# A change to a kernel

A Trainium2 kernel in Tile for eight cores. Each change is traced through the code before it is run; then its result is given, and at the end why.

## The inputs

From the reference program:

~~~python
kernel_name = 'mk_flamingo_gated_d1_seqx_r4_a6f72b'
~~~

The reference program's inputs, by name, type and shape, before any split over the cores:

~~~text
x: bfloat16 [4, 512, 512]
ctx_512: bfloat16 [4, 512, 128]
g_xattn: bfloat16 [1]
g_ffn: bfloat16 [1]
L0_xattn_W_k: bfloat16 [128, 128]
L0_xattn_b_k: bfloat16 [128]
L0_xattn_ln_gamma: bfloat16 [512]
L0_xattn_ln_beta: bfloat16 [512]
L0_ffn_gate_weight: bfloat16 [8, 512]
L0_ffn_w_gate: bfloat16 [8, 352, 512]
L0_ffn_w_up: bfloat16 [8, 352, 512]
L0_ffn_w_down: bfloat16 [8, 512, 352]
L0_ffn_sw_gate: bfloat16 [704, 512]
L0_ffn_sw_up: bfloat16 [704, 512]
L0_ffn_sw_down: bfloat16 [512, 704]
~~~

## The kernel

This version passes the check below.

~~~python
from concourse import bass, mybir
from concourse.libnrt import (
    PhysicalAddress,
    get_dma_mask_from_physical,
    logical_to_physical_core_id,
)
F32 = mybir.dt.float32
BF = mybir.dt.bfloat16
I32 = mybir.dt.int32
ALU = mybir.AluOpType
ACTF = mybir.ActivationFunctionType
AX = mybir.AxisListType
C8 = ("core_a", "core_b", "hbm")
E, CAP = 8, 128
ROUND = 128
FT = (128, 128, 96)
S512 = 512 ** -0.5
def input_shard_spec():
    return {
        "x": (("core_a", "core_b"), "hbm", None),
        "ctx_512": (("core_a", "core_b"), None, None),
        "L0_ffn_w_gate": (C8, None, None),
        "L0_ffn_w_up": (C8, None, None),
        "L0_ffn_w_down": (C8, None, None),
        "L0_ffn_sw_gate": ("hbm", ("core_a", "core_b")),
        "L0_ffn_sw_up": ("hbm", ("core_a", "core_b")),
        "L0_ffn_sw_down": (("core_a", "core_b"), "hbm"),
    }
def flat(ap):
    n = len(ap.shape) - 1
    names = " ".join("abcd"[:n])
    return ap.rearrange(f"p {names} -> p ({names})") if n > 1 else ap
def flat8(ap):
    n = len(ap.shape) - 2
    names = " ".join("abcd"[:n])
    return ap.rearrange(f"p r {names} -> p r ({names})") if n > 1 else ap
def kernel(tc, ins, outs):
    with tc.sbuf_pool(name="sb", bufs=1) as sb, tc.psum_pool(name="pm", bufs=1) as pmm, tc.manual_schedule():
        body(tc, ins, outs[0], sb, pmm)
def body(tc, ins, out, sb, pmm):
    nc = tc.nc
    V, S, G, PE, SP = nc.vector, nc.scalar, nc.gpsimd, nc.tensor, nc.sync
    def tile(shape, dt, name):
        return sb.tile(shape, dt, name=name)
    mm = [pmm.tile([128, 512], F32, name=f"mm{i}") for i in range(5)]
    tw = pmm.tile([128, 512], F32, name="tw")
    acc = [pmm.tile([128, 512], F32, name=f"acc{i}") for i in range(2)]
    turn = [0]
    def bank():
        turn[0] += 1
        return mm[turn[0] % 5]
    def bf(t):
        return t[:].bitcast(BF)
    x_sb = tile([128, 2, 512], BF, "x_sb")
    ctx_sb = tile([128, 4, 128], BF, "ctx_sb")
    w_sb = tile([128, 128], BF, "w_sb")
    gb = tile([1, 2, 512], BF, "gb")
    gx = tile([128, 2], BF, "gx")
    gw_sb = tile([8, 512], BF, "gw_sb")
    sg_sb = tile([88, 4, 128], BF, "sg_sb")
    su_sb = tile([88, 4, 128], BF, "su_sb")
    sd_sb = tile([128, 352], BF, "sd_sb")
    wg_sb = tile([128, 3, 512], BF, "wg_sb")
    wu_sb = tile([128, 3, 512], BF, "wu_sb")
    wd_sb = tile([128, 4, 352], BF, "wd_sb")
    SP.dma_start(out=ctx_sb[:], in_=ins["ctx_512"][0].rearrange("(p m) c -> p m c", m=4))
    SP.dma_start(out=x_sb[:], in_=ins["x"][0].rearrange("(i p) h -> p i h", p=128))
    SP.dma_start(out=sg_sb[:], in_=ins["L0_ffn_sw_gate"].rearrange("(p m) h -> p m h", m=4))
    SP.dma_start(out=su_sb[:], in_=ins["L0_ffn_sw_up"].rearrange("(p m) h -> p m h", m=4))
    SP.dma_start(out=gb[:, 0, :], in_=ins["L0_xattn_ln_gamma"][:].unsqueeze(0))
    SP.dma_start(out=gb[:, 1, :], in_=ins["L0_xattn_ln_beta"][:].unsqueeze(0))
    SP.dma_start(out=sd_sb[:], in_=ins["L0_ffn_sw_down"][:, :])
    for m in range(3):
        for dst, nm in ((wg_sb, "L0_ffn_w_gate"), (wu_sb, "L0_ffn_w_up")):
            SP.dma_start(out=dst[0:FT[m], m, :], in_=ins[nm][0, 128 * m:128 * m + FT[m], :])
    SP.dma_start(out=wd_sb[:], in_=ins["L0_ffn_w_down"][0].rearrange("(c p) f -> p c f", p=128))
    ident = tile([128, 128], BF, "ident")
    onesm = tile([128, 128], BF, "onesm")
    ones1 = tile([128, 128], BF, "ones1")
    neg1 = tile([1, 128], BF, "neg1")
    nhalf = tile([128, 1], F32, "nhalf")
    warm = tile([128, 1], F32, "warm")
    nonem = tile([128, 1], BF, "nonem")
    utri = tile([128, 128], BF, "utri")
    iota = tile([128, 512], F32, "iota")
    iotab = tile([128, CAP], BF, "iotab")
    iotah = tile([128, 512], mybir.dt.float16, "iotah")
    gT = tile([128, 3, E * CAP], BF, "gT")
    yT = tile([128, 4, 512 + CAP], BF, "yT")
    xs = tile([128, 4, E * CAP], BF, "xs")
    mS = tile([128, 2, 352], BF, "mS")
    mSD = tile([128, 384], BF, "mSD")
    sb_su = tile([128, 3, 256], BF, "su")
    mG = [tile([128, 4, 2, fm], BF, f"mG{m}") for m, fm in enumerate(FT)]
    mD = [tile([128, 384], BF, f"mD{h}") for h in range(4)]
    aS = tile([128, 8, 2, 352], BF, "aS")
    aSD = tile([128, 8, 3, 128], BF, "aSD")
    aGt = [tile([128, 64 * fm + 128 - fm], BF, f"aG{m}") for m, fm in enumerate(FT)]
    aG = [t[:, 0:64 * fm].rearrange("p (r f) -> p r f", r=8) for t, fm in zip(aGt, FT)]
    aD = [tile([128, 8, 3, 128], BF, f"aD{h}") for h in range(4)]
    o_sb = tile([128, 4, 256], BF, "o_sb")
    o_all = tile([128, 4, 8, 256], BF, "o_all")
    V.memset(ident[:], 0.0)
    V.memset(nhalf[:], -0.5)
    V.memset(onesm[:], 1.0 / 512)
    V.memset(nonem[:], -1.0 / 512)
    V.memset(ones1[:], 1.0)
    V.memset(neg1[:], -1.0)
    V.memset(acc[0][96:128, 128:192], 0.0)
    V.memset(aGt[2][:, 64 * 96:], 0.0)
    for n in (3, 4, 1):
        V.memset(mm[n][:], 0.0)
    S.activation(warm[:], nhalf[:], ACTF.Exp)
    for n in (2, 0):
        S.activation(mm[n][:], nhalf[:, 0:1].to_broadcast([128, 512]), ACTF.Copy, scale=0.0)
    G.affine_select(out=ident[:], in_=ident[:], compare_op=ALU.not_equal, fill=1.0, base=0,
                    pattern=[[-1, 128]], channel_multiplier=1)
    G.dma_start(out=w_sb[:], in_=ins["L0_xattn_W_k"][:, :])
    G.dma_start(out=gx[:, 0:1], in_=ins["g_xattn"][:].unsqueeze(0).to_broadcast([128, 1]))
    G.dma_start(out=gx[:, 1:2], in_=ins["g_ffn"][:].unsqueeze(0).to_broadcast([128, 1]))
    G.dma_start(out=gw_sb[:], in_=ins["L0_ffn_gate_weight"][:, :])
    pieces = [(flat(mS[:]), flat8(aS[:]))] + [(flat(mG[m][:]), aG[m]) for m in range(3)] + \
        [(mD[h][:], flat8(aD[h][:])) for h in range(2)] + [(mSD[:], flat8(aSD[:]))] + \
        [(mD[h][:], flat8(aD[h][:])) for h in range(2, 4)]
    with tc.collective(replica_groups=[list(range(8))], shared_outs=[a for _, a in pieces] + [o_all[:]],
                       sems=len(pieces) + 6) as cc:
        def gather(n):
            m_, a_ = pieces[n]
            inc = cc.remote_dma_broadcast_einops(a_, m_, remote_sem=cc.sems[n], repeat="R p f -> S p R f")
            cc.wait_inc(cc.sems[n], inc, acquire=[a_])
        for _ in range(17):
            PE.matmul(acc[1][:, 0:128], onesm[:], ones1[:], start=True, stop=True)
        xT = tile([128, 4, 256], BF, "xT")
        p_x = [bf(bank()), bf(bank())]
        xv = x_sb[:].rearrange("p i (q m) -> p i m q", m=4)
        def x_T(u):
            for m in range(2):
                for i in range(2):
                    PE.transpose(p_x[u][:, m * 256 + i * 128:m * 256 + i * 128 + 128], xv[:, i, 2 * u + m, :], ident[:])
            S.copy(xT[:, 2 * u:2 * u + 2, :].rearrange("p a b -> p (a b)"), p_x[u][:, 0:512])
        p_mean = bank()
        for m in range(4):
            PE.matmul(p_mean[:, 128:129], ctx_sb[:, m, :], nonem[:], start=(m == 0), stop=(m == 3))
        for m in range(4):
            PE.matmul(p_mean[:, 0:128], onesm[:], ctx_sb[:, m, :], start=(m == 0), stop=(m == 3))
        cmean = tile([128, 129], F32, "cmean")
        V.tensor_copy(cmean[:], p_mean[:, 0:129])
        p_c = bf(bank())
        for m in range(4):
            PE.transpose(p_c[:, m * 128:(m + 1) * 128], ctx_sb[:, m, :], ident[:])
        ctxcT = tile([128, 512], BF, "ctxcT")
        S.activation(ctxcT[:].rearrange("c (p m) -> c m p", m=4), p_c[:, 0:512].rearrange("c (m p) -> c m p", m=4),
                     ACTF.Identity, bias=cmean[:, 128:129])
        ctxc = tile([128, 4, 128], BF, "ctxc")
        V.tensor_tensor(ctxc[:], ctx_sb[:], cmean[:, 0:128].unsqueeze(1).to_broadcast([128, 4, 128]), ALU.subtract)
        x_T(0)
        p_a = bank()
        PE.matmul(p_a[:, 0:128], w_sb[:], w_sb[:], start=True, stop=True)
        a_sb = tile([128, 128], BF, "a_sb")
        V.tensor_copy(a_sb[:], p_a[:, 0:128])
        st = [tile([128, 6], F32, f"st{i}") for i in range(2)]
        mv = [tile([128, 2], F32, f"mv{i}") for i in range(2)]
        epsb = [tile([128, 1], F32, f"epsb{i}") for i in range(2)]
        m2 = [tile([128, 1], F32, f"m2{i}") for i in range(2)]
        nb = [tile([128, 1], F32, f"nb{i}") for i in range(2)]
        V.bn_stats(st[0][:], x_sb[:, 0, :])
        x_T(1)
        p_u, p_ac = mm[0], acc[0]
        PE.matmul(p_ac[:], a_sb[:], ctxcT[:], start=True, stop=True)
        acT = tile([128, 512], BF, "acT")
        V.tensor_copy(acT[:], p_ac[:])
        p = bf(tw)
        for q, t in enumerate((sg_sb, su_sb)):
            for m in range(4):
                o = q * 352 + m * 88
                PE.transpose(p[:, o:o + 88], t[:, m, :], ident[0:88, 0:88])
        S.copy(mS[:].rearrange("c q (p m) -> c q m p", m=4), p[:, 0:704].rearrange("c (q m p) -> c q m p", q=2, m=4))
        gather(0)
        for m in range(4):
            PE.matmul(p_u[:, 0:256], ctxc[:, m, :], xT[:, m, :], start=(m == 0), stop=(m == 3))
        ngam, nbet = tile([128, 512], BF, "ngam"), mm[2]
        for q, t in enumerate((mm[1], nbet)):
            PE.matmul(t[:], neg1[:], gb[:, q, :], start=True, stop=True)
        uT = tile([128, 256], BF, "uT")
        S.copy(uT[:], p_u[:, 0:256])
        tg = tile([128, 2], F32, "tg")
        S.activation(tg[:], gx[:], ACTF.Tanh)
        tgx, tgf = tg[:, 0:1], tg[:, 1:2]
        V.bn_stats(st[1][:], x_sb[:, 1, :])
        for i in range(2):
            V.bn_aggr(mv[i][:], st[i][:])
        for i in range(2):
            V.tensor_scalar(epsb[i][:], mv[i][:, 1:2], 1e-5, 512e-6, ALU.add, ALU.mult)
        for i in range(2):
            V.scalar_tensor_tensor(m2[i][:], tgx, 1.0 / 512, mv[i][:, 0:1], ALU.mult, ALU.add)
        for i in range(2):
            V.tensor_scalar(nb[i][:], m2[i][:], -S512, None, ALU.mult)
        def gate_up_T(m, t):
            fm = FT[m]
            p = bf(t)
            for k in range(4):
                for q, w in enumerate((wg_sb, wu_sb)):
                    o = (k * 2 + q) * fm
                    PE.transpose(p[:, o:o + fm], w[0:fm, m, k * 128:(k + 1) * 128], ident[0:fm, 0:fm])
            return flat(mG[m][:]), p[:, 0:8 * fm]
        def down_T(src, dst, t, o):
            p = bf(t)
            for m, fm in enumerate(FT):
                PE.transpose(p[0:fm, o + m * 128:o + (m + 1) * 128], src[:, 128 * m:128 * m + fm], ident[:])
            return dst[:], p[:, o:o + 384]
        p_s = [mm[3], mm[4]]
        p_w = mm[0]
        turn[0] = 0
        def spin(n, t=p_w):
            for _ in range(n):
                PE.matmul(t[:], a_sb[:], acT[:], start=True, stop=True)
        for i in range(2):
            PE.matmul(p_s[i][:], uT[:, i * 128:(i + 1) * 128], acT[:], start=True, stop=True)
        dG = [gate_up_T(m, (acc[1], tw, acc[0])[m]) for m in range(3)]
        r, ssq = [], []
        for i in range(2):
            q_ = tile([128, 1], F32, f"ssq{i}")
            S.activation(xs[:, i, 0:512], p_s[i][:], ACTF.Square, scale=S512, accum_out=q_[:])
            ssq.append(q_)
            if i == 0:
                S.copy(ngam[:], mm[1][:])
        S.copy(*dG[0])
        for i in range(2):
            v = tile([128, 1], F32, f"v{i}")
            V.tensor_scalar(v[:], ssq[i][:], epsb[i][:], None, ALU.add)
            r_ = tile([128, 1], F32, f"r{i}")
            G.tensor_tensor(r_[:], v[:], nhalf[:], ALU.pow)
            r.append(r_)
        gather(1)
        G.affine_select(out=utri[:], in_=ones1[:], compare_op=ALU.is_gt, fill=0.0, base=0,
                        pattern=[[1, 128]], channel_multiplier=-1)
        G.iota(iota[:], pattern=[[1, 512]], base=0, channel_multiplier=0, allow_small_or_imprecise_dtypes=True)
        G.tensor_scalar_add(iotab[:], iota[:, 0:CAP], 1.0)
        G.tensor_copy(iotah[:], iota[:])
        zt = [tile([128, 512], F32, f"zt{i}") for i in range(2)]
        ex = [tile([128, 512], F32, f"ex{i}") for i in range(2)]
        x2 = tile([128, 2, 512], F32, "x2")
        xhi = tile([128, 2, 512], BF, "xhi")
        xlo = tile([128, 2, 512], BF, "xlo")
        xhT = tile([128, 4, 256], BF, "xhT")
        xlT = tile([128, 4, 256], BF, "xlT")
        nmx = [tile([128, 1], F32, f"mx{i}") for i in range(2)]
        sm = [tile([128, 1], F32, f"sm{i}") for i in range(2)]
        rs = [tile([128, 1], F32, f"rs{i}") for i in range(2)]
        var = [tile([128, 1], F32, f"var{i}") for i in range(2)]
        vv = [tile([128, 1], F32, f"vv{i}") for i in range(2)]
        r2 = [tile([128, 1], F32, f"r2{i}") for i in range(2)]
        nm = [tile([128, 1], F32, f"nm{i}") for i in range(2)]
        def logit(i):
            V.scalar_tensor_tensor(zt[i][:], p_s[i][:], r[i][:], ngam[:], ALU.mult, ALU.mult)
        def top(i):
            V.tensor_tensor_reduce(zt[i][:], zt[i][:], nbet[:], 1.0, 3.0e38, ALU.add, ALU.min, nmx[i][:])
            S.activation(ex[i][:], zt[i][:], ACTF.Exp, scale=-1.0, bias=nmx[i][:], accum_out=sm[i][:])
        def ratio(i):
            V.reciprocal(rs[i][:], sm[i][:])
            V.tensor_mul(rs[i][:], rs[i][:], tgx)
        def residual(i):
            V.scalar_tensor_tensor(x2[:, i, :], ex[i][:], rs[i][:], x_sb[:, i, :], ALU.mult, ALU.add)
        def square(i):
            S.activation(xs[:, 2 + i, 0:512], x2[:, i, :], ACTF.Square, scale=S512, bias=nb[i][:], accum_out=var[i][:])
        def rstd(i):
            V.tensor_scalar_add(vv[i][:], var[i][:], 1e-5)
            G.tensor_tensor(r2[i][:], vv[i][:], nhalf[:], ALU.pow)
        def norm(i):
            V.tensor_scalar(xhi[:, i, :], x2[:, i, :], m2[i][:], r2[i][:], ALU.subtract, ALU.mult)
        def norm32(i):
            S.activation(ex[i][:], x2[:, i, :], ACTF.Identity, scale=r2[i][:], bias=nm[i][:])
        def shift(i):
            V.scalar_tensor_tensor(nm[i][:], m2[i][:], -1.0, r2[i][:], ALU.mult, ALU.mult)
        p_h = [bf(bank()), bf(bank())]
        def xhi_T(i):
            for k in range(4):
                PE.transpose(p_h[i][:, k * 128:(k + 1) * 128], xhi[:, i, k * 128:(k + 1) * 128], ident[:])
        def xh_evac(i):
            (S.copy, V.tensor_copy)[i](xhT[:, :, i * 128:(i + 1) * 128],
                                       p_h[i][:, 0:512].rearrange("p (k t) -> p k t", k=4))
        logit(0)
        dD = [down_T(wd_sb[:, h, :], mD[h], acc[1], 384 * h) for h in range(2)]
        top(0)
        S.copy(*dG[1])
        S.copy(*dD[0])
        gather(2)
        logit(1)
        spin(10)
        dD += [down_T(wd_sb[:, 2 + h, :], mD[2 + h], tw, 384 * h) for h in range(2)]
        gwT = tile([128, 4, 8], BF, "gwT")
        p_g = bf(tw)[:, 1024 - 32:1024]
        for k in range(4):
            PE.transpose(p_g[:, k * 8:(k + 1) * 8], gw_sb[:, k * 128:(k + 1) * 128], ident[0:8, 0:8])
        spin(6)
        ratio(0)
        residual(0)
        square(0)
        top(1)
        rstd(0)
        S.copy(*dG[2])
        gather(3)
        S.copy(*dD[1])
        shift(0)
        norm(0)
        xhi_T(0)
        xh_evac(0)
        ratio(1)
        residual(1)
        square(1)
        spin(2)
        rstd(1)
        norm32(0)
        shift(1)
        norm(1)
        norm32(1)
        S.activation(warm[:], var[1][:], ACTF.Silu)
        G.memset(gT[96:128, 2, :], 0.0)
        for h in range(4):
            G.memset(yT[:, h, :], 0.0)
        gs = tile([128, 6, 256], BF, "gs")
        aSDv = aSD[:].rearrange("p (c s) t h -> p s t c h", s=2)
        sl = [tile([128, 512], BF, f"sl{i}") for i in range(4)]
        nsl = [0]
        su = sb_su
        def silu(pg, rows):
            nsl[0] = (nsl[0] + 1) % 4
            o = sl[nsl[0]][0:rows, 0:pg.shape[1]]
            S.activation(o, pg[0:rows, :], ACTF.Silu)
            return o
        def shared(ft, i):
            n = FT[ft]
            b = bank()
            for q in range(2):
                for half in range(2):
                    o = q * 256 + half * 128
                    for k in range(4):
                        PE.matmul(b[0:n, o:o + 128], aS[:, 2 * k + half, q, ft * 128:ft * 128 + n],
                                  xhT[:, k, i * 128:(i + 1) * 128], start=(k == 0), stop=(k == 3))
            s_ = silu(b[:, 0:256], n)
            o = gs[0:n, 2 * ft:2 * ft + 2, i * 128:(i + 1) * 128]
            u = b[0:n, 256:512]
            eng = V
            if i == 1:
                S.copy(su[0:n, ft, :], u)
                u, eng = su[0:n, ft, :], G
            return lambda: eng.tensor_tensor(o, s_.rearrange("p (a b) -> p a b", a=2),
                                             u.rearrange("p (a b) -> p a b", a=2), ALU.mult)
        mul00 = shared(0, 0)
        V.tensor_tensor(xlo[:, 0, :], ex[0][:], xhi[:, 0, :], ALU.subtract)
        mul10 = shared(1, 0)
        xhi_T(1)
        xh_evac(1)
        V.tensor_tensor(xlo[:, 1, :], ex[1][:], xhi[:, 1, :], ALU.subtract)
        V.tensor_copy(flat(gwT[:]), p_g)
        dSD = down_T(sd_sb, mSD, acc[0], 0)
        mul20 = shared(2, 0)
        gather(4)
        gather(5)
        p_l = bf(bank())
        for i in range(2):
            for k in range(4):
                PE.transpose(p_l[:, i * 512 + k * 128:i * 512 + (k + 1) * 128], xlo[:, i, k * 128:(k + 1) * 128], ident[:])
        V.tensor_copy(xlT[:].rearrange("p k (i t) -> p i k t", i=2), p_l.rearrange("p (i k t) -> p i k t", i=2, k=4))
        mul00()
        mul10()
        mul01 = shared(0, 1)
        mul20()
        for i in range(2):
            for n, src in enumerate((xhT, xlT)):
                for k in range(4):
                    PE.matmul(acc[1][:, i * 8:i * 8 + 8], src[:, k, i * 128:(i + 1) * 128], gwT[:, k, :],
                              start=(n == 0 and k == 0), stop=(n == 1 and k == 3))
        S.copy(*dSD)
        S.copy(*dD[2])
        S.copy(*dD[3])
        lg = tile([128, 2, 8], F32, "lg")
        V.tensor_copy(flat(lg[:]), acc[1][:, 0:16])
        m8 = tile([128, 2, 8], F32, "m8")
        i8 = tile([128, 2, 8], mybir.dt.uint32, "i8")
        for i in range(2):
            V.max(out=m8[:, i, :], in_=lg[:, i, :])
        for i in range(2):
            V.max_index(out=i8[:, i, :], in_max=m8[:, i, :], in_values=lg[:, i, :])
        els = tile([128, 2, 2, 2, 8], F32, "els")
        es = els[:, 0]
        iota8 = iota[:, 0:8].unsqueeze(1).unsqueeze(1).to_broadcast([128, 2, 2, 8])
        pick = i8[:, :, 0:2].rearrange("p i s -> p s i").unsqueeze(3).to_broadcast([128, 2, 2, 8])
        for q, op in enumerate((ALU.is_equal, ALU.is_gt)):
            V.tensor_tensor(els[:, q], iota8, pick, op)
        mx2 = tile([128, 2, 2, 8], BF, "mx2")
        V.tensor_tensor(mx2[:].rearrange("p i q e -> p q i e"), els[:, :, 0], els[:, :, 1], ALU.add)
        dd = tile([128, 2, 8], F32, "dd")
        V.tensor_tensor(dd[:], m8[:], m8[:, :, 0:1].to_broadcast([128, 2, 8]), ALU.subtract)
        th = tile([128, 2, 8], F32, "th")
        S.activation(flat(th[:]), flat(dd[:]), ACTF.Tanh, scale=0.5)
        mul01()
        mul11 = shared(1, 1)
        p_pos = acc[1][:, 64:96]
        PE.matmul(p_pos[:, 0:8], utri[:], mx2[:, 0, 0, :], start=True, stop=True)
        PE.matmul(p_pos[:, 8:16], ones1[:], mx2[:, 0, 0, :], start=True, stop=False)
        PE.matmul(p_pos[:, 8:16], utri[:], mx2[:, 1, 0, :], start=False, stop=True)
        for i in range(2):
            PE.matmul(p_pos[:, 16:32], ones1[:], mx2[:, i].rearrange("p a b -> p (a b)"),
                      start=(i == 0), stop=(i == 1))
        mul21 = shared(2, 1)
        P = tile([128, 2, 8, CAP], BF, "P")
        pc = p_pos[:, 0:16].rearrange("p (i e) -> p i e", i=2)
        pmb = tile([128, 2, 8], BF, "pmb")
        V.scalar_tensor_tensor(pmb[:], pc, 1.0, mx2[:, :, 0, :], ALU.add, ALU.mult)
        pmf = tile([128, 8], F32, "pmf")
        V.scalar_tensor_tensor(pmf[:], pc[:, 1, :], 1.0, mx2[:, 1, 0, :], ALU.add, ALU.mult)
        tab = tile([1, 24], I32, "tab")
        V.tensor_scalar(tab[:, 0:8], p_pos[0:1, 16:24], 1.0, float(ROUND), ALU.max, ALU.min)
        for i, hf in ((0, 0), (1, 0), (0, 1)):
            V.tensor_tensor(P[:, i, 4 * hf:4 * hf + 4], iotab[:].unsqueeze(1).to_broadcast([128, 4, CAP]),
                            pmb[:, i, 4 * hf:4 * hf + 4].unsqueeze(2).to_broadcast([128, 4, CAP]), ALU.is_equal)
        for e in range(4, 8):
            G.tensor_scalar(P[:, 1, e, :], iotab[:], pmf[:, e:e + 1], None, ALU.is_equal)
        V.tensor_copy(tab[:, 8:16], p_pos[0:1, 24:32])
        pos = tile([128, 32], F32, "pos")
        V.tensor_copy(pos[:], p_pos)
        over = tile([1, 1], F32, "over")
        V.tensor_reduce(over[:], p_pos[0:1, 16:24], AX.X, ALU.max)
        V.tensor_scalar(tab[:, 16:17], over[:], float(ROUND), None, ALU.is_gt)
        pv = pos[:, 0:16].rearrange("p (i e) -> p i e", i=2)
        el = tile([128, 2, 8], F32, "el")
        hm = tile([128, 2, 8], F32, "hm")
        V.tensor_scalar(hm[:], th[:], -1.0, 1.0, ALU.mult, ALU.add)
        V.tensor_scalar_add(el[:], th[:], 1.0)
        V.reciprocal(hm[:], hm[:])
        gather(6)
        mul11()
        mul21()
        _, cnts = nc.values_load_multi_w_load_instructions(
            tab[0:1, 0:8], engines=[mybir.EngineType.PE], min_val=1, max_val=ROUND,
            skip_runtime_bounds_check_because="the table is clamped to this range where it is written")
        srs = [PE.shape_register(e) for e in range(8)]
        for e0, e1 in ((0, 3), (3, 6), (6, 8)):
            PE.move_shape(srs[e0:e1], [[(1, cnts[e])] for e in range(e0, e1)])
        for hf in range(2):
            for k in range(4):
                p_d = bank()
                for ee in range(4):
                    e = 4 * hf + ee
                    for i in range(2):
                        PE.matmul(p_d[:, ee * CAP:(ee + 1) * CAP].shape_from_register(srs[e]),
                                  xhi[:, i, k * 128:(k + 1) * 128], P[:, i, e, :].shape_from_register(srs[e]),
                                  start=(i == 0), stop=(i == 1), skip_group_check=True)
                (S.copy, V.tensor_copy)[k % 2](xs[:, k, hf * 512:(hf + 1) * 512], p_d[:])
        def gate_up(m, hf, by_pool=False):
            fm = FT[m]
            pg, pu = bank(), bank()
            for q, dst in enumerate((pg, pu)):
                for ee in range(4):
                    e = 4 * hf + ee
                    for k in range(4):
                        w0 = ((e * 4 + k) * 2 + q) * fm
                        PE.matmul(dst[:, ee * CAP:(ee + 1) * CAP].shape_from_register(srs[e]),
                                  aGt[m][:, w0:w0 + 128],
                                  xs[:, k, e * CAP:(e + 1) * CAP].shape_from_register(srs[e]),
                                  start=(k == 0), stop=(k == 3), skip_group_check=True)
            s_ = silu(pg, fm)
            o = gT[0:fm, m, hf * 512:(hf + 1) * 512]
            if by_pool:
                u = sb_su[0:fm, 0:2, :].rearrange("p a b -> p (a b)")
                S.copy(u, pu[0:fm, :])
                G.tensor_tensor(o, s_[0:fm, :], u, ALU.mult)
            else:
                V.tensor_tensor(o, s_[0:fm, :], pu[0:fm, :], ALU.mult)
        Wm = tile([128, 2, 512], BF, "Wm")
        wab = [zt[i // 2][:].bitcast(BF)[:, 512 * (i % 2):512 * (i % 2) + 512] for i in range(4)]
        def weigh(i):
            for s in range(2):
                V.tensor_scalar(wab[2 * i + s], iotah[:], gp[:, s, i:i + 1], wm[:, s, i:i + 1],
                                        ALU.is_equal, ALU.mult)
            G.tensor_add(Wm[:, i, :], wab[2 * i], wab[2 * i + 1])
        pm2 = tile([128, 2, 8], BF, "pm2")
        wt = tile([128, 2, 2, 8], F32, "wt")
        def second_round(ba, bb):
            bas = xlT[:, :, 0:128]
            gas = xlT[:, 0:3, 128:256]
            P2 = P[:, :, 0, :]
            V.tensor_scalar_add(pm2[:], pmb[:], -float(ROUND))
            V.tensor_tensor(wt[:].rearrange("p s i e -> p (s i) e"), es[:].rearrange("p s i e -> p (s i) e"),
                            wv[:].rearrange("p s i -> p (s i)").unsqueeze(2).to_broadcast([128, 4, 8]), ALU.mult)
            V.tensor_tensor(wt[:, 0], wt[:, 0], wt[:, 1], ALU.add)
            with tc.For_i(0, 8, 1) as e:
                V.tensor_tensor(P2, iotab[:].unsqueeze(1).to_broadcast([128, 2, CAP]),
                                pm2[:, :, bass.ds(e, 1)].to_broadcast([128, 2, CAP]), ALU.is_equal)
                for k in range(4):
                    for i in range(2):
                        PE.matmul(ba[:, k * CAP:(k + 1) * CAP], xhi[:, i, k * 128:(k + 1) * 128], P2[:, i, :],
                                  start=(i == 0), stop=(i == 1), skip_group_check=True)
                V.tensor_copy(bas, ba[:].rearrange("p (k n) -> p k n", k=4))
                for m, fm in enumerate(FT):
                    for q, t in enumerate((ba, bb)):
                        for k in range(4):
                            PE.matmul(t[0:fm, m * CAP:(m + 1) * CAP],
                                      aGt[m][:, bass.ds(e * (8 * fm) + (k * 2 + q) * fm, fm)], bas[:, k, :],
                                      start=(k == 0), stop=(k == 3), skip_group_check=True)
                for r, c0, c1 in ((128, 0, 2), (96, 2, 3)):
                    S.activation(sl[0][0:r, c0 * CAP:c1 * CAP], ba[0:r, c0 * CAP:c1 * CAP], ACTF.Silu)
                    V.tensor_tensor(gas[0:r, c0:c1, :],
                                    sl[0][0:r, c0 * CAP:c1 * CAP].rearrange("p (m n) -> p m n", n=CAP),
                                    bb[0:r, c0 * CAP:c1 * CAP].rearrange("p (m n) -> p m n", n=CAP), ALU.mult)
                for h in range(4):
                    for m, fm in enumerate(FT):
                        PE.matmul(ba[:, h * 128:(h + 1) * 128], gas[0:fm, m, :],
                                  aD[h][0:fm, bass.ds(e, 1), m, :], start=(m == 0), stop=(m == 2),
                                  skip_group_check=True)
                V.tensor_copy(xlo[:, 0, :], ba[:])
                V.tensor_tensor(P2, P2, wt[:, 0, :, bass.ds(e, 1)].to_broadcast([128, 2, CAP]), ALU.mult)
                for i in range(2):
                    PE.transpose(bf(bb)[:, i * 128:(i + 1) * 128], P2[:, i, :], ident[:])
                V.tensor_copy(xlo[:, 1, 0:256], bf(bb)[:, 0:256])
                for i, t in enumerate((ba, bb)):
                    PE.matmul(t[:], xlo[:, 1, i * 128:(i + 1) * 128], xlo[:, 0, :], start=True, stop=True)
                    V.scalar_tensor_tensor(x2[:, i, :], t[:], tgf, x2[:, i, :], ALU.mult, ALU.add)
        y = tile([128, 4, 512], BF, "y")
        WT = tile([128, 4, 256], BF, "WT")
        def down(h, hf):
            p_y = bank()
            for ee in range(4):
                e = 4 * hf + ee
                for m in range(3):
                    PE.matmul(p_y[:, ee * CAP:(ee + 1) * CAP].shape_from_register(srs[e]),
                              aD[h][:, e, m, :],
                              gT[:, m, e * CAP:(e + 1) * CAP].shape_from_register(srs[e]),
                              start=(m == 0), stop=(m == 2), skip_group_check=True)
            return p_y
        def pack(h, hf, p_y, ees=range(4)):
            for ee in ees:
                e = 4 * hf + ee
                (V.tensor_copy, S.copy)[h % 2](yT[:, h, bass.ds(offs[h % 2][e], CAP)],
                                               p_y[:, ee * CAP:(ee + 1) * CAP])
        def unpack(h):
            p = bf(bank() if h % 2 else tw)[:, 0:512]
            for s in range(4):
                PE.transpose(p[:, s * 128:(s + 1) * 128], yT[:, h, s * 128:(s + 1) * 128], ident[:])
            (V.tensor_copy, S.copy)[h % 2](y[:, :, h * 128:(h + 1) * 128], p.rearrange("p (s t) -> p s t", s=4))
        def combine(c):
            for i in range(2):
                for s in range(4):
                    PE.matmul(acc[i][:, c * 256:(c + 1) * 256], WT[:, s, i * 128:(i + 1) * 128],
                              y[:, s, c * 256:(c + 1) * 256], start=False, stop=(s == 3), skip_group_check=True)
        def finish(c):
            for i in range(2):
                V.scalar_tensor_tensor(o_sb[:, 2 * c + i, :], acc[i][:, c * 256:(c + 1) * 256], tgf,
                                       x2[:, i, c * 256:(c + 1) * 256], ALU.mult, ALU.add)
        def shared_down(c):
            for i in range(2):
                for t in range(6):
                    n = FT[t // 2]
                    PE.matmul(acc[i][:, c * 256:(c + 1) * 256], gs[0:n, t, i * 128:(i + 1) * 128],
                              aSDv[0:n, t % 2, t // 2, 2 * c:2 * c + 2], start=(t == 0), stop=False,
                              skip_group_check=True)
        gather(7)
        z8 = tile([128, 2], F32, "z8")
        den = tile([128, 2], F32, "den")
        wv = tile([128, 2, 2], F32, "wv")
        t1 = tile([128, 2, 2, 8], F32, "t1")
        t2 = tile([128, 2, 2, 8], F32, "t2")
        lp = tile([128, 2, 2], F32, "lp")
        op = tile([128, 2, 2], F32, "op")
        gp = tile([128, 2, 2], F32, "gp")
        wm = tile([128, 2, 2], F32, "wm")
        V.tensor_mul(el[:], el[:], hm[:])
        V.tensor_tensor(t1[:, 0], es[:, 0], pv, ALU.mult)
        V.tensor_reduce(z8[:], el[:], AX.X, ALU.add)
        V.tensor_tensor(t1[:, 1], es[:, 1], pv, ALU.mult)
        V.scalar_tensor_tensor(den[:], z8[:], 1e-20, el[:, :, 1], ALU.mult, ALU.add)
        V.tensor_tensor(t2[:].rearrange("p a b e -> p (a b) e"), es[:].rearrange("p a b e -> p (a b) e"),
                        pos[:, 24:32].unsqueeze(1).to_broadcast([128, 4, 8]), ALU.mult)
        V.tensor_scalar_add(den[:], den[:], 1.0)
        V.tensor_reduce(lp[:], t1[:], AX.X, ALU.add)
        gate_up(0, 0)
        V.reciprocal(wv[:, 0, :], den[:])
        V.tensor_reduce(op[:], t2[:], AX.X, ALU.add)
        V.tensor_mul(wv[:, 1, :], wv[:, 0, :], el[:, :, 1])
        V.tensor_add(gp[:], lp[:], op[:])
        V.scalar_tensor_tensor(wm[:], lp[:], float(ROUND), wv[:], ALU.is_lt, ALU.mult)
        gate_up(1, 0)
        weigh(0)
        gate_up(2, 0)
        _, flag = nc.values_load_multi_w_load_instructions(
            tab[0:1, 16:17], min_val=0, max_val=1, skip_runtime_bounds_check_because="the result of a comparison")
        offs = []
        for eng in (mybir.EngineType.DVE, mybir.EngineType.Activation):
            _, o = nc.values_load_multi_w_load_instructions(
                tab[0:1, 8:16], engines=[eng], min_val=0, max_val=512,
                skip_runtime_bounds_check_because="prefix sums of at most 512 assignments")
            offs.append(o)
        gather(8)
        gate_up(0, 1, True)
        weigh(1)
        p00 = down(0, 0)
        pack(0, 0, p00)
        gate_up(1, 1)
        p10 = down(1, 0)
        pack(1, 0, p10)
        gate_up(2, 1)
        p_wt = bf(tw)
        for s in range(4):
            for i in range(2):
                PE.transpose(p_wt[:, s * 256 + i * 128:s * 256 + (i + 1) * 128], Wm[:, i, s * 128:(s + 1) * 128],
                             ident[:])
        S.copy(flat(WT[:]), p_wt)
        with tc.If(flag[0] != 0, preferred_fallthrough_block=False):
            second_round(mm[(turn[0] - 1) % 5], tw)
        p01 = down(0, 1)
        pack(0, 1, p01)
        p11 = down(1, 1)
        pack(1, 1, p11)
        shared_down(0)
        unpack(0)
        unpack(1)
        p20 = down(2, 0)
        pack(2, 0, p20, (0, 1, 2))
        p30 = down(3, 0)
        p21 = down(2, 1)
        pack(3, 0, p30)
        combine(0)
        finish(0)
        pack(2, 0, p20, (3,))
        p31 = down(3, 1)
        pack(2, 1, p21)
        pack(3, 1, p31)
        shared_down(1)
        unpack(2)
        unpack(3)
        combine(1)
        finish(1)
        ov = out[:, :, :].rearrange("b (q i p) (c h) -> p c i (b q) h", q=2, i=2, p=128, c=2)
        whole, lo, hi = slice(0, 128), slice(0, 64), slice(64, 128)
        parts = [(0, whole), (1, whole), (2, lo), (2, hi), (3, lo), (3, hi)]
        for arm in tc.SwitchCoreId([mybir.EngineType.Pool, mybir.EngineType.SP]):
            me = arm.logical % 8
            here = int(arm) % 128
            phys = [logical_to_physical_core_id(arm.logical - me + k, arm.node_id_4 & 1, trn_type="TRN2")
                    for k in range(8)]
            to = PhysicalAddress.from_phys(phys[0], node_id=arm.node_id_4)
            for j, (n, r) in enumerate(parts):
                s = cc.sems[len(pieces) + j]
                if me:
                    cc.remote_dma(o_all[r, n, me], o_sb[r, n], remote_sem=s, pid=to.pnc, routing_id=to.rid,
                                  dma_engine_mask=get_dma_mask_from_physical(here, phys[0]))
                else:
                    if n % 2 == 0 and r.start == 0:
                        for i in range(2):
                            SP.dma_start(out=ov[:, n // 2, i, 0], in_=o_sb[:, n + i])
                    cc.wait_entry_barrier(synchronizes=[o_all[r, n]])
                    total = sum(bin(get_dma_mask_from_physical(phys[k], here)).count("1") for k in range(1, 8))
                    cc.wait_inc(s, total, acquire=[o_all[r, n, 1:8]])
                    SP.dma_start(out=ov[r, n // 2, n % 2, 1:8], in_=o_all[r, n, 1:8])
~~~

## The check

Each version is built for the chip and then run in the instruction-level simulator with its race detector on. The run must end, and the outputs must be finite and agree with the reference within bounds. A version can fail by a data race, a semaphore race, a deadlock, NaN or inf, wrong values, a read of memory that it has not written, or a refusal by the build. The simulator fills memory that was never written with NaN and refuses most reads of bytes that still belong to an earlier tile. Tile gives a tile its slot at its first write; tiles of one tag take their slots in the order in which the code first writes them, while other ready work may be reordered; a deadlock over slots is found when the kernel is built.

## Change 1, to the kernel above

~~~diff
--- before.py
+++ after.py
@@ -225,19 +225,24 @@
             if i == 0:
                 S.copy(ngam[:], mm[1][:])
         S.copy(*dG[0])
-        for i in range(2):
+        def rsim(i):
             v = tile([128, 1], F32, f"v{i}")
             V.tensor_scalar(v[:], ssq[i][:], epsb[i][:], None, ALU.add)
             r_ = tile([128, 1], F32, f"r{i}")
             G.tensor_tensor(r_[:], v[:], nhalf[:], ALU.pow)
             r.append(r_)
+        rsim(0)
+        zt = [tile([128, 512], F32, f"zt{i}") for i in range(2)]
+        def logit(i):
+            V.scalar_tensor_tensor(zt[i][:], p_s[i][:], r[i][:], ngam[:], ALU.mult, ALU.mult)
+        logit(0)
+        rsim(1)
         gather(1)
         G.affine_select(out=utri[:], in_=ones1[:], compare_op=ALU.is_gt, fill=0.0, base=0,
                         pattern=[[1, 128]], channel_multiplier=-1)
         G.iota(iota[:], pattern=[[1, 512]], base=0, channel_multiplier=0, allow_small_or_imprecise_dtypes=True)
         G.tensor_scalar_add(iotab[:], iota[:, 0:CAP], 1.0)
         G.tensor_copy(iotah[:], iota[:])
-        zt = [tile([128, 512], F32, f"zt{i}") for i in range(2)]
         ex = [tile([128, 512], F32, f"ex{i}") for i in range(2)]
         x2 = tile([128, 2, 512], F32, "x2")
         xhi = tile([128, 2, 512], BF, "xhi")
@@ -251,8 +256,6 @@
         vv = [tile([128, 1], F32, f"vv{i}") for i in range(2)]
         r2 = [tile([128, 1], F32, f"r2{i}") for i in range(2)]
         nm = [tile([128, 1], F32, f"nm{i}") for i in range(2)]
-        def logit(i):
-            V.scalar_tensor_tensor(zt[i][:], p_s[i][:], r[i][:], ngam[:], ALU.mult, ALU.mult)
         def top(i):
             V.tensor_tensor_reduce(zt[i][:], zt[i][:], nbet[:], 1.0, 3.0e38, ALU.add, ALU.min, nmx[i][:])
             S.activation(ex[i][:], zt[i][:], ACTF.Exp, scale=-1.0, bias=nmx[i][:], accum_out=sm[i][:])
@@ -277,42 +280,40 @@
             for k in range(4):
                 PE.transpose(p_h[i][:, k * 128:(k + 1) * 128], xhi[:, i, k * 128:(k + 1) * 128], ident[:])
         def xh_evac(i):
-            (S.copy, V.tensor_copy)[i](xhT[:, :, i * 128:(i + 1) * 128],
-                                       p_h[i][:, 0:512].rearrange("p (k t) -> p k t", k=4))
-        logit(0)
+            V.tensor_copy(xhT[:, :, i * 128:(i + 1) * 128],
+                          p_h[i][:, 0:512].rearrange("p (k t) -> p k t", k=4))
+        def part(d, a, b):
+            S.copy(d[0][:, a:b], d[1][:, a:b])
         dD = [down_T(wd_sb[:, h, :], mD[h], acc[1], 384 * h) for h in range(2)]
         top(0)
-        S.copy(*dG[1])
-        S.copy(*dD[0])
-        gather(2)
+        part(dG[1], 0, 512)
         logit(1)
+        top(1)
+        ratio(0)
+        residual(0)
+        square(0)
+        part(dG[1], 512, 1024)
         spin(10)
         dD += [down_T(wd_sb[:, 2 + h, :], mD[2 + h], tw, 384 * h) for h in range(2)]
         gwT = tile([128, 4, 8], BF, "gwT")
         p_g = bf(tw)[:, 1024 - 32:1024]
         for k in range(4):
             PE.transpose(p_g[:, k * 8:(k + 1) * 8], gw_sb[:, k * 128:(k + 1) * 128], ident[0:8, 0:8])
-        spin(6)
-        ratio(0)
-        residual(0)
-        square(0)
-        top(1)
+        spin(1)
+        ratio(1)
+        residual(1)
+        square(1)
         rstd(0)
-        S.copy(*dG[2])
-        gather(3)
-        S.copy(*dD[1])
+        rstd(1)
+        gather(2)
         shift(0)
         norm(0)
         xhi_T(0)
-        xh_evac(0)
-        ratio(1)
-        residual(1)
-        square(1)
-        spin(2)
-        rstd(1)
         norm32(0)
         shift(1)
         norm(1)
+        xh_evac(0)
+        xhi_T(1)
         norm32(1)
         S.activation(warm[:], var[1][:], ACTF.Silu)
         G.memset(gT[96:128, 2, :], 0.0)
@@ -346,36 +347,38 @@
                 u, eng = su[0:n, ft, :], G
             return lambda: eng.tensor_tensor(o, s_.rearrange("p (a b) -> p a b", a=2),
                                              u.rearrange("p (a b) -> p a b", a=2), ALU.mult)
+        p_l = bf(bank())
+        def xlo_T(i):
+            for k in range(4):
+                PE.transpose(p_l[:, i * 512 + k * 128:i * 512 + (k + 1) * 128], xlo[:, i, k * 128:(k + 1) * 128],
+                             ident[:])
+        def low(i):
+            V.tensor_tensor(xlo[:, i, :], ex[i][:], xhi[:, i, :], ALU.subtract)
+        low(0)
+        xh_evac(1)
+        low(1)
         mul00 = shared(0, 0)
-        V.tensor_tensor(xlo[:, 0, :], ex[0][:], xhi[:, 0, :], ALU.subtract)
+        xlo_T(0)
         mul10 = shared(1, 0)
-        xhi_T(1)
-        xh_evac(1)
-        V.tensor_tensor(xlo[:, 1, :], ex[1][:], xhi[:, 1, :], ALU.subtract)
+        xlo_T(1)
         V.tensor_copy(flat(gwT[:]), p_g)
-        dSD = down_T(sd_sb, mSD, acc[0], 0)
+        mul00()
+        S.copy(*dG[2])
+        gather(3)
+        V.tensor_copy(xlT[:].rearrange("p k (i t) -> p i k t", i=2), p_l.rearrange("p (i k t) -> p i k t", i=2, k=4))
         mul20 = shared(2, 0)
-        gather(4)
-        gather(5)
-        p_l = bf(bank())
-        for i in range(2):
-            for k in range(4):
-                PE.transpose(p_l[:, i * 512 + k * 128:i * 512 + (k + 1) * 128], xlo[:, i, k * 128:(k + 1) * 128], ident[:])
-        V.tensor_copy(xlT[:].rearrange("p k (i t) -> p i k t", i=2), p_l.rearrange("p (i k t) -> p i k t", i=2, k=4))
-        mul00()
         mul10()
-        mul01 = shared(0, 1)
-        mul20()
+        p_lg = acc[1][:, 400:416]
         for i in range(2):
             for n, src in enumerate((xhT, xlT)):
                 for k in range(4):
-                    PE.matmul(acc[1][:, i * 8:i * 8 + 8], src[:, k, i * 128:(i + 1) * 128], gwT[:, k, :],
+                    PE.matmul(p_lg[:, i * 8:i * 8 + 8], src[:, k, i * 128:(i + 1) * 128], gwT[:, k, :],
                               start=(n == 0 and k == 0), stop=(n == 1 and k == 3))
-        S.copy(*dSD)
-        S.copy(*dD[2])
-        S.copy(*dD[3])
+        mul20()
+        S.copy(*dD[0])
+        gather(4)
         lg = tile([128, 2, 8], F32, "lg")
-        V.tensor_copy(flat(lg[:]), acc[1][:, 0:16])
+        V.tensor_copy(flat(lg[:]), p_lg)
         m8 = tile([128, 2, 8], F32, "m8")
         i8 = tile([128, 2, 8], mybir.dt.uint32, "i8")
         for i in range(2):
@@ -394,15 +397,17 @@
         V.tensor_tensor(dd[:], m8[:], m8[:, :, 0:1].to_broadcast([128, 2, 8]), ALU.subtract)
         th = tile([128, 2, 8], F32, "th")
         S.activation(flat(th[:]), flat(dd[:]), ACTF.Tanh, scale=0.5)
-        mul01()
-        mul11 = shared(1, 1)
-        p_pos = acc[1][:, 64:96]
+        mul01 = shared(0, 1)
+        p_pos = acc[1][:, 416:448]
         PE.matmul(p_pos[:, 0:8], utri[:], mx2[:, 0, 0, :], start=True, stop=True)
         PE.matmul(p_pos[:, 8:16], ones1[:], mx2[:, 0, 0, :], start=True, stop=False)
         PE.matmul(p_pos[:, 8:16], utri[:], mx2[:, 1, 0, :], start=False, stop=True)
         for i in range(2):
             PE.matmul(p_pos[:, 16:32], ones1[:], mx2[:, i].rearrange("p a b -> p (a b)"),
                       start=(i == 0), stop=(i == 1))
+        mul11 = shared(1, 1)
+        dSD = down_T(sd_sb, mSD, acc[0], 0)
+        S.copy(*dD[1])
         mul21 = shared(2, 1)
         P = tile([128, 2, 8, CAP], BF, "P")
         pc = p_pos[:, 0:16].rearrange("p (i e) -> p i e", i=2)
@@ -417,19 +422,13 @@
                             pmb[:, i, 4 * hf:4 * hf + 4].unsqueeze(2).to_broadcast([128, 4, CAP]), ALU.is_equal)
         for e in range(4, 8):
             G.tensor_scalar(P[:, 1, e, :], iotab[:], pmf[:, e:e + 1], None, ALU.is_equal)
-        V.tensor_copy(tab[:, 8:16], p_pos[0:1, 24:32])
         pos = tile([128, 32], F32, "pos")
-        V.tensor_copy(pos[:], p_pos)
         over = tile([1, 1], F32, "over")
-        V.tensor_reduce(over[:], p_pos[0:1, 16:24], AX.X, ALU.max)
-        V.tensor_scalar(tab[:, 16:17], over[:], float(ROUND), None, ALU.is_gt)
         pv = pos[:, 0:16].rearrange("p (i e) -> p i e", i=2)
         el = tile([128, 2, 8], F32, "el")
         hm = tile([128, 2, 8], F32, "hm")
-        V.tensor_scalar(hm[:], th[:], -1.0, 1.0, ALU.mult, ALU.add)
-        V.tensor_scalar_add(el[:], th[:], 1.0)
-        V.reciprocal(hm[:], hm[:])
-        gather(6)
+        gather(5)
+        mul01()
         mul11()
         mul21()
         _, cnts = nc.values_load_multi_w_load_instructions(
@@ -448,6 +447,17 @@
                                   xhi[:, i, k * 128:(k + 1) * 128], P[:, i, e, :].shape_from_register(srs[e]),
                                   start=(i == 0), stop=(i == 1), skip_group_check=True)
                 (S.copy, V.tensor_copy)[k % 2](xs[:, k, hf * 512:(hf + 1) * 512], p_d[:])
+        S.copy(*dSD)
+        gather(6)
+        S.copy(*dD[2])
+        S.copy(*dD[3])
+        V.tensor_copy(tab[:, 8:16], p_pos[0:1, 24:32])
+        V.tensor_copy(pos[:], p_pos)
+        V.tensor_reduce(over[:], p_pos[0:1, 16:24], AX.X, ALU.max)
+        V.tensor_scalar(tab[:, 16:17], over[:], float(ROUND), None, ALU.is_gt)
+        V.tensor_scalar(hm[:], th[:], -1.0, 1.0, ALU.mult, ALU.add)
+        V.tensor_scalar_add(el[:], th[:], 1.0)
+        V.reciprocal(hm[:], hm[:])
         def gate_up(m, hf, by_pool=False):
             fm = FT[m]
             pg, pu = bank(), bank()
@@ -555,7 +565,6 @@
                     PE.matmul(acc[i][:, c * 256:(c + 1) * 256], gs[0:n, t, i * 128:(i + 1) * 128],
                               aSDv[0:n, t % 2, t // 2, 2 * c:2 * c + 2], start=(t == 0), stop=False,
                               skip_group_check=True)
-        gather(7)
         z8 = tile([128, 2], F32, "z8")
         den = tile([128, 2], F32, "den")
         wv = tile([128, 2, 2], F32, "wv")
@@ -581,8 +590,9 @@
         V.tensor_add(gp[:], lp[:], op[:])
         V.scalar_tensor_tensor(wm[:], lp[:], float(ROUND), wv[:], ALU.is_lt, ALU.mult)
         gate_up(1, 0)
+        gather(7)
+        gate_up(0, 1, True)
         weigh(0)
-        gate_up(2, 0)
         _, flag = nc.values_load_multi_w_load_instructions(
             tab[0:1, 16:17], min_val=0, max_val=1, skip_runtime_bounds_check_because="the result of a comparison")
         offs = []
@@ -591,14 +601,10 @@
                 tab[0:1, 8:16], engines=[eng], min_val=0, max_val=512,
                 skip_runtime_bounds_check_because="prefix sums of at most 512 assignments")
             offs.append(o)
+        gate_up(1, 1)
+        weigh(1)
         gather(8)
-        gate_up(0, 1, True)
-        weigh(1)
-        p00 = down(0, 0)
-        pack(0, 0, p00)
-        gate_up(1, 1)
-        p10 = down(1, 0)
-        pack(1, 0, p10)
+        gate_up(2, 0)
         gate_up(2, 1)
         p_wt = bf(tw)
         for s in range(4):
@@ -607,26 +613,29 @@
                              ident[:])
         S.copy(flat(WT[:]), p_wt)
         with tc.If(flag[0] != 0, preferred_fallthrough_block=False):
-            second_round(mm[(turn[0] - 1) % 5], tw)
+            second_round(mm[(turn[0] + 1) % 5], tw)
+        p00 = down(0, 0)
         p01 = down(0, 1)
+        pack(0, 0, p00)
         pack(0, 1, p01)
+        p10 = down(1, 0)
         p11 = down(1, 1)
+        pack(1, 0, p10)
         pack(1, 1, p11)
+        unpack(0)
         shared_down(0)
-        unpack(0)
         unpack(1)
-        p20 = down(2, 0)
-        pack(2, 0, p20, (0, 1, 2))
-        p30 = down(3, 0)
-        p21 = down(2, 1)
-        pack(3, 0, p30)
         combine(0)
         finish(0)
-        pack(2, 0, p20, (3,))
+        p20 = down(2, 0)
+        p21 = down(2, 1)
+        pack(2, 0, p20)
+        pack(2, 1, p21)
+        shared_down(1)
+        p30 = down(3, 0)
         p31 = down(3, 1)
-        pack(2, 1, p21)
+        pack(3, 0, p30)
         pack(3, 1, p31)
-        shared_down(1)
         unpack(2)
         unpack(3)
         combine(1)
~~~

### Trace

1. Hunks in order.
 - The `r`/`v` loop becomes `rsim(i)`. `zt` and `logit` move up, and `logit(0)` now runs between `rsim(0)` and `rsim(1)`.
 - `xh_evac` always uses V. `part` copies `dG[1]` in two halves.
 - Softmax tail is reordered: `top(1)` is earlier, fewer spins on mm[0], `gather(2)` after `rstd(1)`, `xhi_T(1)` before `norm32(1)`.
 - `p_l = bf(bank())` now precedes the six `shared` calls. `xlo` work is split. `dG[2]`/`gather(3)`, `dD[0]`/`gather(4)` come later.
 - Logits move to `acc[1][:, 400:416]`, positions to `acc[1][:, 416:448]`.
 - `dSD` and `dD[1]` move after the position matmuls. `mul01` is later. Copies of `tab[:, 8:17]`, `pos`, `hm`, `el` go after dispatch, as do the copies of `dSD`, `dD[2]`, `dD[3]`.
 - `gate_up`, `weigh`, `gather(7)`, `gather(8)` are reordered. `second_round` takes `mm[(turn[0] + 1) % 5]`.
 - `down`/`pack`/`unpack`/`shared_down` are reordered.

2. First hunk. `logit(0)` reads `p_s[0]` (mm[3]), `r[0]` and `ngam`. `r[0]` is appended by `rsim(0)`; `ngam` is copied in the preceding `ssq` loop at `i == 0`. `zt` is created on the line above. The later `for j, (n, r)` rebinds `r`, but only after both `logit` calls. Closed.

3. Bank count from `turn[0] = 0`. `p_h`: 1, 2 → mm[1], mm[2]. `p_l`: 3 → mm[3]. shared(0,0) 4 → mm[4]; (1,0) 5 → mm[0]; (2,0) 6 → mm[1]; (0,1) 7 → mm[2]; (1,1) 8 → mm[3]; (2,1) 9 → mm[4]. The eight `p_d`: 10..17 → mm[0],1,2,3,4,0,1,2. gate_up(0,0) 18, 19 → mm[3], mm[4]; (1,0) mm[0], mm[1]; (0,1) mm[2], mm[3]; (1,1) mm[4], mm[0]; (2,0) mm[1], mm[2]; (2,1) 28, 29 → mm[3], mm[4].

4. Is any bank rewritten in program order before its reader?
 - mm[2] is `nbet`, last read by `top(1)`; `xhi_T(1)` comes later.
 - mm[1] is the ngam source, copied before `xhi_T(0)`; `xh_evac(0)` precedes shared(2,0).
 - mm[3] is `p_s[0]`, read by the square and by `logit(0)`, before `xlo_T(0)`; `xlT` is copied before shared(1,1).
 - mm[4] holds shared(0,0), whose `u` is read by `mul00()`, before shared(2,1).
 - mm[0] is read by `mul10()` and mm[1] by `mul20()`, both before dispatch. The `i == 1` calls copy `u` by `S.copy` at once.
 No overwrite before a read.

5. `second_round(mm[(29 + 1) % 5], tw)` gets mm[0]. Does mm[0] hold anything live? Its last user is gate_up(1,1)'s `pu`, consumed by `V.tensor_tensor`; `p00 = down(0, 0)` takes turn 30, mm[0], only after the If. `tw` holds `p_wt`, copied by `S.copy(flat(WT[:]), p_wt)` above the If. No `down` bank is pending at the If. It also overwrites `xlT`, `xlo`, `P` and `sl[0]`, none of which is read afterwards; `x2` is meant to accumulate.

6. acc[1]. dD[0] and dD[1] occupy bf16 columns 0..768, which is fp32 columns 0..384, and now remain unread while logits and positions are written. Columns 400..448 do not overlap. The `start=True` matmuls clear bits over the whole bank; does that harm the waiting transposes? The Trainium skill's PSUM page says only bits are cleared and unwritten bytes keep their data, and nothing accumulates onto the transposes. The logit groups run one after another, each to `stop` before the next `start`; the two-matmul groups at 8:16 and 16:32 likewise. `p_pos` is read by V after dispatch; nothing writes acc[1] until `shared_down(0)`.

7. Is there a bank collision, with PE writing columns 400.. while ACT copies dD[0]? Both accesses go through the one tensor `acc[1]`, and Tile serializes two engines on one bank within a tensor. Closed by the shared tile.

8. acc[0]: `dG[2]` sits there until `S.copy(*dG[2])`, which now precedes `dSD = down_T(sd_sb, mSD, acc[0], 0)`. The `dSD` copy comes after dispatch and before `shared_down(0)`. tw: `part(dG[1], 512, 1024)` precedes the dD[2], dD[3] transposes; halves 0:512 and 512:1024 cover all 4·2·128 = 1024 columns. `p_g` at bf16 992..1024 is copied into `gwT` before the logits; dD[2] and dD[3] at 0..768 are copied before `p_wt` fills tw.

9. Gathers against their sources. 2 = mG[1], after both parts. 3 = mG[2], after `S.copy(*dG[2])`. 4 = mD[0], 5 = mD[1], each after its copy. 6 = mSD, after `S.copy(*dSD)`. 7 and 8 = mD[2], mD[3], after theirs. Consumers: gate_up(1,0) follows gather(2); gate_up(2,·) follows gather(3); `second_round` and every `down` follow gather(8); `shared_down` follows gather(6). Each gather has its own semaphore and all appear once.

10. Could a Pool wait inside a gather block a producer of the same gather on another core? Each broadcast's source is an ACT copy whose needs all stand earlier in the text: dSD's copy needs the dispatch, which needs P from Pool instructions before `gather(5)`. Every core runs the same order, so the dependencies run forward only. `mul01()` on Pool follows `gather(5)`, but nothing that gather needs depends on it. No cycle.

11. `sl` rotation: shared calls take sl[1], sl[2], sl[3], sl[0], sl[1], sl[2]. `mul00` (sl[1]) and `mul10` (sl[2]) precede shared(1,1) and shared(2,1). gate_up(0,0) takes sl[3] after `mul20()`; gate_up(1,0) takes sl[0] after `mul01()`. `sb_su` is rewritten by gate_up(0,1,True), after the Pool multiplies.

12. Moved scalars. PE loads `tab[0:1, 0:8]`, written before dispatch; `tab[:, 8:17]` is written before the flag and offset loads. `el`, `hm` and `pos` are written before `V.tensor_mul(el...)` and `t1`. `weigh(0)` and `weigh(1)` follow `gp` and `wm`, and precede the `Wm` transposes. `zt` is dead by then. `norm32(i)` writes `ex[i]` after `residual(i)` has read it, and `low(i)` follows `norm32(i)`.

13. Stale columns beyond the register counts: every mm bank has been written before, and reading bf16 pairs as fp32 leaves the upper bf16's finite exponent, so no NaN. `pack` must go ascending in e, so that each tail is overwritten by the next expert: `pack(0,0)` then `pack(0,1)`, and likewise for h = 1, 2, 3. It holds, now without the old split at expert 3.

14. Tail. down banks: p00 mm[0], p01 mm[1], p10 mm[2], p11 mm[3], unpack(1) mm[4], p20 mm[0], p21 mm[1], p30 mm[2], p31 mm[3], unpack(3) mm[4]; each is packed before reuse. `shared_down(0)` opens columns 0:256, `combine(0)` accumulates and `finish(0)` reads them before `shared_down(1)` clears the bank's bits. `combine(1)` follows `shared_down(1)` with no other start in acc between. The sums are the same.

15. The V evacuation of `p_h[0]` is PSUM bf16 read to SBUF, legal by the PSUM page's access table. Arithmetic and shapes are unchanged otherwise. The riskiest new access is the logits and positions in acc[1] beside unread dD[0], dD[1]; `acc[1][:, 400:416]`, lying above fp32 column 384, closes it. A pass is forecast.

Verdict before the run: it passes the check (chance of passing: 88 in 100).

### Result

The version passed the check.

## Why change 1 passed

A near version read memory that it had not written, or went out of bounds:

~~~text
concourse.bass_interp.WorkerFailure: Worker process crashed during simulation: 1 (exit code 1), 2 (exit code 1), 3 (exit code 1), 4 (exit code 1), 5 (exit code 1), 6 (exit code 1), 7 (exit code 1), 8 (exit code 1)
Worker 1 raised RuntimeError: Attempt to read data for sbuf tensor mSD_151 (id: 33) accessed memory that's uninitialized
(The other workers' errors are in this exception's `raised`, and on stderr.)
~~~

From that version to this one:

~~~diff
--- before.py
+++ after.py
@@ -432,5 +432,4 @@
         mul11()
         mul21()
-        gather(6)
         _, cnts = nc.values_load_multi_w_load_instructions(
             tab[0:1, 0:8], engines=[mybir.EngineType.PE], min_val=1, max_val=ROUND,
@@ -450,4 +449,5 @@
                 (S.copy, V.tensor_copy)[k % 2](xs[:, k, hf * 512:(hf + 1) * 512], p_d[:])
         S.copy(*dSD)
+        gather(6)
         S.copy(*dD[2])
         S.copy(*dD[3])
~~~

The change delays the evacuation of the shared-expert down weights. `S.copy(*dSD)`, the only write of `mSD`, now stands after the dispatch loop that fills `xs`, so the broadcast that reads `mSD` has to come later still. The line that keeps this right is `gather(6)` placed directly after `S.copy(*dSD)`; `pieces[6]` is `(mSD[:], flat8(aSD[:]))`.

The near version differs only there: its `gather(6)` stands after `mul21()`, before the dispatch, while the copy stays behind the loop. Its message names `mSD_151` and "accessed memory that's uninitialized". A read that precedes the only write in program order has no earlier write to depend on, so Tile adds no wait for the later copy and the send reads unwritten SBUF.

Each other broadcast also follows its source's copies: `part(dG[1], 512, 1024)` before `gather(2)`, `S.copy(*dG[2])` before `gather(3)`, `S.copy(*dD[0])` before `gather(4)`, `S.copy(*dD[1])` before `gather(5)`, the last two copies before `gather(7)` and `gather(8)`.

The rule, program order of a buffer's write and read, comes from the code and the message. On a chip the near version would likely send stale bytes; not run.

The trace in hindsight. Step 9 decided it: "6 = mSD, after `S.copy(*dSD)`" is exactly the pair that the near version breaks.

Step 10 is false, as a data dependency, in "dSD's copy needs the dispatch": that copy needs the transposes into acc[0] and merely follows the dispatch copies in ACT's order. That every copy's needs stand earlier in the text is true. Its worry about a Pool wait inside a gather does not apply to the `cc.wait_inc` itself, which by default executes nothing and holds no engine.

Step 11 omits gate_up(0,1) and later, which reuse `sl` only after their readers; the count it gives holds.

Step 6, and step 15 after it, are wrong that dD[0] is still unread when the positions are written: `S.copy(*dD[0])` stands after the logit matmuls and before the position matmuls, so only dD[1] waits beside both.

The pass settles, for the simulator, the reuse of acc[1] beside the unread transposes in steps 6 and 7.

To carry over. When a change delays the copy that fills a broadcast's source, check that the broadcast is still written after that copy, buffer by buffer, because a read written before the only write gets no wait for it.
